# A change to a kernel

A Trainium2 kernel in raw Bass. Each change is traced through the code before it is run; then its result is given, and at the end why.

## The inputs

The reference program's inputs, by name, type and shape:

~~~text
x: float32 [16, 128, 256]
ctx_1024: float32 [16, 128, 256]
mask_BxS2_ff1: float32 [16, 128]
L0_xattn_Wq: float32 [256, 256]
L0_xattn_bq: float32 [256]
L0_xattn_Wk: float32 [256, 256]
L0_xattn_bk: float32 [256]
L0_xattn_Wv: float32 [256, 256]
L0_xattn_bv: float32 [256]
L0_xattn_Wo: float32 [256, 256]
L0_xattn_bo: float32 [256]
L0_ffn_Wr: float32 [256, 8]
L0_ffn_rb: float32 [8]
L0_ffn_W1: float32 [8, 256, 512]
L0_ffn_W2: float32 [8, 512, 256]
L0_ffn_W3: float32 [8, 256, 512]
L0_ffn_Ws1: float32 [256, 512]
L0_ffn_Ws2: float32 [512, 256]
L0_ffn_Ws3: float32 [256, 512]
L1_xattn_Wq: float32 [256, 256]
L1_xattn_bq: float32 [256]
L1_xattn_Wk: float32 [256, 256]
L1_xattn_bk: float32 [256]
L1_xattn_Wv: float32 [256, 256]
L1_xattn_bv: float32 [256]
L1_xattn_Wo: float32 [256, 256]
L1_xattn_bo: float32 [256]
L1_ffn_router_weight: float32 [16, 256]
L1_ffn_e_bias: float32 [16]
L1_ffn_gate_w: float32 [16, 128, 256]
L1_ffn_up_w: float32 [16, 128, 256]
L1_ffn_down_w: float32 [16, 256, 128]
L1_ffn_sh_gate_w: float32 [256, 256]
L1_ffn_sh_up_w: float32 [256, 256]
L1_ffn_sh_down_w: float32 [256, 256]
~~~

## The kernel

This version passes the check below. Parts that the changes do not touch are left out, as marked.

~~~python
from contextlib import ExitStack
import numpy as np
import concourse.bass as bass
from concourse import mybir
B, S, D = 16, 128, 256
HEADS, HD = 16, 16
P = 128
KT = D // P
BLK = 4
NBLK = B // BLK
TOK = B * S
N = BLK * S
GRP = 4
NG = HEADS // GRP
VW = 50
RING, RINGT = 6, 3
E0, E1 = 8, 16
TOP0, TOP1 = 2, 4
UNITS = 18
EPS = 1e-5
LOGIT_SCALE = 1.0 / 16.0
# ... lines 22 to 30 stand in the diff
    AX = mybir.AxisListType
    ds = bass.ds
    ctx = ExitStack()
    with ctx:
        def sb(stack, name, shape, dt):
            return stack.enter_context(nc.sbuf_tensor(name, shape, dt))
        def sem(name):
            return ctx.enter_context(nc.semaphore(name))
        xres = sb(ctx, "xres", [P, B, D], F32)
        xT_hi = sb(ctx, "xT_hi", [P, KT, TOK], F32R)
        xT_lo = sb(ctx, "xT_lo", [P, KT, TOK], F32R)
        ident = sb(ctx, "ident", [P, P], F32)
        stats = sb(ctx, "stats", [P, 2, BLK, 6], F32)
        meanvar = sb(ctx, "meanvar", [P, NBLK, BLK, 2], F32)
        std = sb(ctx, "std", [P, NBLK, BLK], F32)
        rstd = sb(ctx, "rstd", [P, NBLK, BLK], F32)
        shift = sb(ctx, "shift", [P, NBLK, BLK], F32)
# ... lines 48 to 54 stand in the diff
        bv_row = [sb(ctx, f"bv_row{l}", [P, D], F32) for l in range(2)]
        bo_row = [sb(ctx, f"bo_row{l}", [P, D], F32) for l in range(2)]
        NE, TOPS = [E0, E1], [TOP0, TOP1]
# ... lines 58 to 62 left out
        score = sb(ctx, "score", [P, B, EW], F32)
        taken = sb(ctx, "taken", [P, B, EW], F32)
        top8 = sb(ctx, "top8", [P, B, 8], F32)
        rt = [sb(ctx, f"rt{i}", [P, B, E1], F32) for i in range(2)]
        r1 = [sb(ctx, f"r1_{i}", [P, B, 4], F32) for i in range(4)]
        gate = sb(ctx, "gate", [P, UNITS, B], F32)
        place = sb(ctx, "place", [P, 2, B], I32)
        place_w = sb(ctx, "place_w", [P, 2, B], F32)
        at = ExitStack()
        ctx_raw = sb(at, "ctx_raw", [P, KT, N], F32)
        ctx_hi = sb(at, "ctx_hi", [P, KT, N], F32R)
        ctx_lo = sb(at, "ctx_lo", [P, KT, N], F32R)
        aw_hi = sb(at, "aw_hi", [P, 6, KT, D], F32R)
        aw_lo = sb(at, "aw_lo", [P, 6, KT, D], F32R)
        rope_b = sb(at, "rope_b", [P, 2, N], F32)
        qk = sb(at, "qk", [P, 2, N], F32)
        k_parts = sb(at, "k_parts", [P, 2, KT, N], F32R)
        kexp = [sb(at, f"kexp{i}", [P, 2, NG, GRP, S], F32R) for i in range(2)]
        v32 = sb(at, "v32", [P, 2, 2, D], F32)
        v_parts = sb(at, "v_parts", [P, BLK, HEADS, VW], BF16)
# ... lines 83 to 89 left out
        oT_hi = sb(at, "oT_hi", [P, KT, N], F32R)
        oT_lo = sb(at, "oT_lo", [P, KT, N], F32R)
        st = ExitStack()
# ... lines 93 to 100 stand in the diff
        w_hi = [sb(ft, f"w_hi{i}", [P, 1536], F32R) for i in range(2)]
        y_sb = sb(ft, "y_sb", [P, 2, 2, D], F32)
        w_lo = [sb(ft, f"w_lo{i}", [P, 1536], F32R) for i in range(2)]
# ... lines 104 to 118 stand in the diff
        pos = sb(ft, "pos", [P, B, E0], F32)
        pos1 = sb(ft, "pos1", [P, B, E0], F32)
        hit = sb(ft, "hit", [P, B, E0], F32)
        pair_pos = sb(ft, "pair_pos", [P, 2, B], F32)
        cmp_e = sb(ft, "cmp_e", [P, E0, E0], F32)
# ... lines 124 to 136 stand in the diff
        s_rope = sem("s_rope")
        s_wsplit = [sem(f"s_route_split{l}") for l in range(2)]
        def stage_sems(names, l):
            return {n: sem(f"{n}_{l}") for n in names}
        LN = {n: sem(n) for n in ("ln_stat", "ln_var", "ln_std", "ln_rstd", "ln_xn", "ln_T", "ln_hi", "ln_lo")}
        AT = [stage_sems(["aw_in0", "aw_in1", "kdma0", "kdma1", "aw_hi", "aw_lo", "ctx_in", "ctx_hi", "ctx_lo",
                          "proj", "qk", "qkhi", "qklo", "vps", "v32", "vhi", "vones", "vres", "vmid", "vlo",
                          "kzero", "score", "max", "sub", "exp", "pT", "phi", "plo", "pv", "ocopy", "oadd", "rden",
                          "o", "oT", "ohi", "olo", "wo", "xadd", "xbo"], l)
              for l in range(2)]
# ... lines 147 to 161 stand in the diff
        STEPS = 2 * NBLK
# ... lines 163 to 165 left out
            return it * (STEPS * J) + (ls * J + j)
# ... lines 167 to 182 stand in the diff
                sp.dma_start(bo_row[1][:], arow[1][1:2, :].to_broadcast([P, D])).then_inc(s_in, 16)
                for l in range(2):
                    sp.dma_start(route_w[l][:], rw[l]).then_inc(s_in, 16)
                    sp.dma_start(route_b[l][:], rrow[l].to_broadcast([P, NE[l]])).then_inc(s_in, 16)
            for l in range(2):
                a, f, J = AT[l], FF[l], JT[l]
                if l > 0:
                    sp.wait_ge(TS["ycopy"], TILES)
                    sp.dma_start(ctx_raw[:], ctxT[:, :, 0:N]).then_inc(a["ctx_in"], 16)
                for i, w in enumerate(W_ORDER[l]):
                    if l == 0 and i < 2:
                        continue
# ... lines 195 to 200 stand in the diff
                    sp.wait_ge(a["qklo"], n * 4 + 2)
                    for b in range(BLK):
                        if b >= 2:
                            sp.wait_ge(a["score"], n * GROUPS + (b - 1) * NG)
                        for g2 in range(2):
                            for j in range(GRP):
                                rows = slice(64 * g2 + HD * j, 64 * g2 + HD * (j + 1))
# ... lines 208 to 224 stand in the diff
                if l == 0:
                    sp.dma_start(sort_c[:], sort_in).then_inc(TS["const_in"], 16)
                    def tile_x(it, q):
                        j = it * 2 + q
                        if isinstance(it, int) and it == 0:
                            pass
                        else:
                            sp.wait_ge(TS["xT"], j - 1)
# ... lines 233 to 257 stand in the diff
                        sp.wait_ge(f["w_lo"], it * 2 + par - 1)
                        src = fw[l][ds(it * 2 + par, 1), :, :].rearrange("u p c -> p (u c)")
                        sp.dma_start(w_raw[:, par, 0:768 * J], src).then_inc(f[f"w_in{par}"], 16)
            sp.wait_ge(FF[1]["acc"], UNITS * NBLK * BLK)
            sp.dma_start(out.rearrange("b s d -> s b d"), xres[:]).then_inc(s_store, 16)
            sp.wait_ge(s_store, 16)
        @block.gpsimd
        def _(pool):
# ... lines 266 to 271 left out
            def split_unit(f, it, par, W):
# ... lines 273 to 276 left out
                pool.wait_ge(f["w_hi"], it * 2 + par + 1)
                nc.gpsimd.tensor_tensor(w_lo[par][:, 0:W], w_raw[:, par, 0:W],
                                        w_hi[par][:, 0:W].bitcast(F32), ALU.subtract).then_inc(f["w_lo"], 1)
            def context_low(a, m):
                pool.wait_ge(a["ctx_hi"], m + 1)
# ... lines 282 to 288 stand in the diff
                def tile_weights(j, h):
                    if j == 1:
                        pool.wait_ge(FF[0]["w_lo"], 2)
                    elif j > 1:
                        pool.wait_ge(TS["w_lo"], 2 * j + h - 3)
                    if j:
                        pool.wait_ge(TS["w_hi"], 2 * j + h - 1)
                    nc.gpsimd.indirect_dma_start(
                        out=w_raw4[2 * (j % 2) + h], out_offset=None, in_=fw[0].rearrange("u p c -> (u p) c"),
                        in_offset=bass.IndirectOffsetOnAxis(ap=w_idx[:, h, j:j + 1], axis=0),
# ... lines 299 to 336 stand in the diff
                pool.wait_ge(s_wsplit[l], 1)
                nc.gpsimd.tensor_tensor(route_wr[l][:, :, 1, :], route_w[l][:],
                                        route_wr[l][:, :, 0, :].bitcast(F32), ALU.subtract).then_inc(s_wsplit[l], 1)
            for l in range(2):
# ... lines 341 to 354 left out
                def rotate(m, i):
                    pool.wait_ge(s_rope, m * 8 + 2 * (i + 1))
                    nc.gpsimd.tensor_tensor(qk[:, i % 2, :], qk[:, i % 2, :], rope_b[:, i % 2, :], ALU.add).then_inc(a["qk"], 1)
                def outputs(n, build):
                    for c in range(2 * BLK):
# ... lines 360 to 364 left out
                        nc.gpsimd.tensor_tensor(dst, raw[:, :, 0:16], raw[:, :, 18:34], ALU.add).then_inc(a["oadd"], 1)
                        pool.wait_ge(a["oadd"], n * 16 + (2 * c + 1))
                        nc.gpsimd.tensor_tensor(dst, dst, raw[:, :, 34:50], ALU.add).then_inc(a["oadd"], 1)
                        pool.wait_ge(a["oadd"], n * 16 + (2 * c + 2))
# ... lines 369 to 390 stand in the diff
                    value_parts(n + 1)
# ... lines 392 to 401 left out
                        split_unit(f, it, par, 768 * JT[l])
# ... lines 403 to 418 stand in the diff
                                             ACT.Copy).then_inc(LN["ln_hi"], 1)
# ... lines 420 to 426 left out
            def tile_rows_high(it, q):
                act.wait_ge(TS["xT"], it * 2 + (q + 1))
                if not (isinstance(it, int) and it == 0):
                    act.wait_ge(TS["up"], it * 4 + (2 * q - 2))
                nc.scalar.activation(xsT_hi[:, q].rearrange("p k t -> p (k t)"), bank[4][:], ACT.Copy).then_inc(TS["xhi"], 1)
# ... lines 432 to 439 stand in the diff
                if s % 2 == 0 and more:
# ... lines 441 to 468 left out
            for l in range(2):
                a, f, J = AT[l], FF[l], JT[l]
                def weights_high(steps):
                    for i in steps:
                        act.wait_ge(a[f"aw_in{i % 2}"], 16 * (i // 2 + 1))
                        nc.scalar.activation(aw_hi[:, W_ORDER[l][i]].rearrange("p k d -> p (k d)"), aw_raw[:, i % 2, :],
                                             ACT.Copy).then_inc(a["aw_hi"], 1)
                def context_high(m):
                    act.wait_ge(a["ctx_in"], m * 16 + 16)
                    nc.scalar.activation(ctx_hi[:], ctx_raw[:], ACT.Copy).then_inc(a["ctx_hi"], 1)
                def unit_high(m, i):
                    if l == 1:
                        act.wait_ge(a["proj"], m * 4 + (i + 1))
                        if i >= 2:
                            act.wait_ge(a["qklo"], m * 4 + (i - 1))
                        nc.scalar.activation(qk[:, i % 2, :], bank[2 * (i % 2)][:], ACT.Identity,
                                             bias=bias_col[l][:, i:i + 1],
                                             scale=0.25 if i >= 2 else 1.0).then_inc(a["qk"], 1)
                    act.wait_ge(a["qk"], m * 4 + (i + 1))
                    dst = k_parts if i < 2 else q_parts
                    nc.scalar.activation(dst[:, 0, i % 2, :], qk[:, i % 2, :], ACT.Copy).then_inc(a["qkhi"], 1)
                def values_high(m):
                    for h in range(2):
                        act.wait_ge(a["v32"], m * 2 + (h + 1))
                        nc.scalar.activation(
                            v_parts[:, 2 * h:2 * h + 2].rearrange("p b h w -> p (b h) w")[:, :, 0:16],
                            v32[:, h].rearrange("p b (h d) -> p (b h) d", h=HEADS), ACT.Copy).then_inc(a["vhi"], 1)
# ... lines 496 to 513 left out
                def attend(n, build):
# ... lines 515 to 532 left out
                    for k in range(KT):
                        act.wait_ge(a["oT"], n * 2 + (k + 1))
                        nc.scalar.activation(oT_hi[:, k, :], bank[4 + k][:], ACT.Copy).then_inc(a["ohi"], 1)
# ... lines 536 to 563 stand in the diff
                nc.scalar.activation(logit[:, :, 0:E], prods[:, :, 0, :], ACT.Copy,
                                     scale=LOGIT_SCALE if l == 0 else 1.0).then_inc(RT["rcopy"], 1)
# ... lines 566 to 589 left out
        def _(dve):
            def ln_dve(m, ready):
                def statistics(n):
                    ready(n)
                    for t in range(BLK):
                        nc.vector.bn_stats(stats[:, n % 2, t, :], xres[:, BLK * n + t, :]).then_inc(LN["ln_stat"], 1)
                    for t in range(BLK):
                        dve.wait_ge(LN["ln_stat"], 4 * (NBLK * m + n) + t + 1)
                        nc.vector.bn_aggr(meanvar[:, n, t, :], stats[:, n % 2, t, :]).then_inc(LN["ln_var"], 1)
                def low(n):
                    for k in range(KT):
                        dve.wait_ge(LN["ln_hi"], 2 * (NBLK * m + n) + k + 1)
                        cols = slice(N * n, N * (n + 1))
                        nc.vector.tensor_tensor(xT_lo[:, k, cols], bank[2 * (n % 2) + k][:],
# ... lines 604 to 616 stand in the diff
            def route(l, f):
                E, K = NE[l], TOPS[l]
# ... lines 619 to 689 left out
            def sort_tokens(V, link, picked, weights):
                E = E0
# ... lines 692 to 695 left out
                V.tensor_copy(pick_bf[:, 0:B, :], picked).then_inc(TS["pick"], 1)
# ... lines 697 to 723 left out
                V.tensor_copy(w_idx[:], w_row[:]).then_inc(TS["idx"], 1)
# ... lines 725 to 733 left out
            def tile_step(it, s, ahead, more):
# ... lines 735 to 740 left out
                nc.vector.tensor_tensor(hid_lo[:, s % 2, 0, :], hid[:, s % 2, :],
                                        hid_hi[:, s % 2, 0, :].bitcast(F32),
                                        ALU.subtract).then_inc(TS["hlo"], 1)
# ... lines 744 to 760 stand in the diff
                    dve.wait_ge(f["y"], step_no(it, ls) * 2 + (sub // 2 + 1))
                    if not (first and ls < NBLK):
                        dve.wait_ge(f["acc"], (step_no(it, ls) - NBLK) * 4 + (sub + 1))
                    rows = xres[:, BLK * n + sub, :]
# ... lines 765 to 769 left out
            def experts(f, J, it, first, between=None):
                for ls in range(STEPS):
                    if between and ls >= STEPS - 2:
                        between(ls - (STEPS - 2))
                    for j in range(J):
# ... lines 775 to 784 left out
                        nc.vector.tensor_tensor(hid_lo[:, ls % 2, j, :], hid[:, r, :],
# ... lines 786 to 792 stand in the diff
            for l in range(2):
                a, f, J = AT[l], FF[l], JT[l]
                def weights_low(steps):
                    for i in steps:
                        w = W_ORDER[l][i]
                        dve.wait_ge(a["aw_hi"], i + 1)
                        nc.vector.tensor_tensor(aw_lo[:, w].rearrange("p k d -> p (k d)"), aw_raw[:, i % 2, :],
                                                aw_hi[:, w].rearrange("p k d -> p (k d)").bitcast(F32),
                                                ALU.subtract).then_inc(a["aw_lo"], 1)
# ... lines 802 to 814 left out
                def unit_low(m, i):
                    r, dst = i % 2, k_parts if i < 2 else q_parts
                    dve.wait_ge(a["qkhi"], m * 4 + (i + 1))
                    nc.vector.tensor_tensor(dst[:, 1, r, :], qk[:, r, :], dst[:, 0, r, :].bitcast(F32),
                                            ALU.subtract).then_inc(a["qklo"], 1)
                def values(m):
                    for h in range(2):
                        dve.wait_ge(a["vps"], m * 2 + (h + 1))
                        nc.vector.tensor_tensor(v32[:, h], bank[h][:].rearrange("p (b d) -> p b d", b=2),
                                                bv_row[l][:].unsqueeze(1).to_broadcast([P, 2, D]),
                                                ALU.add).then_inc(a["v32"], 1)
# ... lines 826 to 839 left out
                def attend(n, build):
# ... lines 841 to 864 left out
                    for h in range(2):
                        dve.wait_ge(a["wo"], n * 2 + (h + 1))
                        rows = xres[:, ds(n * BLK + 2 * h, 2), :] if not isinstance(n, int) else \
# ... lines 868 to 888 stand in the diff
                    attend(n, True)
                attend(NBLK - 1, False)
                ln_dve(2 * l + 1, lambda n: dve.wait_ge(a["xadd"], 2 * n + 2))
# ... lines 892 to 917 left out
        def _(pe):
# ... lines 919 to 971 left out
            def ranks():
# ... lines 973 to 976 left out
                for b in range(B):
                    last = nc.tensor.matmul(dst.rearrange("p (b e) -> p b e", e=E0)[:, b + 1:B + 1, :], ones_bf[:],
                                            pick_bf[:, b, :].unsqueeze(1).to_broadcast([P, B - b, E0]),
                                            start=False, stop=(b == B - 1))
# ... lines 981 to 986 stand in the diff
                    for c in range(2):
                        last = nc.tensor.transpose(bank[4][:, TILE * k + P * c:TILE * k + P * (c + 1)],
                                                   xs[:, q, c, P * k:P * (k + 1)], ident[:])
                last.then_inc(TS["xT"], 1)
# ... lines 991 to 1032 left out
            for l in range(2):
# ... lines 1034 to 1036 left out
                def unit(m, i, first):
# ... lines 1038 to 1043 left out
                    for c, w in enumerate(UNIT_W[l][i]):
                        def wt(part):
                            return lambda k: part[:, w, k, P * (i % 2):P * (i % 2 + 1)]
                        if i < 2:
                            right = (lambda k: ctx_hi[:, k, :], lambda k: ctx_lo[:, k, :])
                        else:
                            right = (lambda k: xT_hi[:, k, block_cols(m)], lambda k: xT_lo[:, k, block_cols(m)])
# ... lines 1051 to 1057 stand in the diff
                    for b in range(BLK):
                        rows = slice(P * b, P * (b + 1))
                        last = products(bank[b // 2][:, D * (b % 2):D * (b % 2 + 1)],
                                        (lambda k: ctx_hi[:, k, rows], lambda k: ctx_lo[:, k, rows]),
                                        (lambda k: aw_hi[:, V_W[l], k, :], lambda k: aw_lo[:, V_W[l], k, :]))
                        if b % 2:
                            last.then_inc(a["vps"], 1)
# ... lines 1065 to 1109 left out
                def attend(n, build):
# ... lines 1111 to 1133 left out
                    for b in range(BLK):
                        rows = slice(P * b, P * (b + 1))
                        last = products(bank[6 + b // 2][:, D * (b % 2):D * (b % 2 + 1)],
                                        (lambda k: oT_hi[:, k, rows], lambda k: oT_lo[:, k, rows]),
# ... lines 1138 to 1157 stand in the diff
                    attend(n, True)
                attend(NBLK - 1, False)
                E = NE[l]
                def router(n):
                    pe.wait_ge(LN["ln_lo"], 2 * (NBLK * (2 * l + 1) + n + 1))
                    if n == 0:
                        pe.wait_ge(s_wsplit[l], 2)
                    for t in range(BLK * n, BLK * (n + 1)):
                        rows = slice(P * t, P * (t + 1))
                        pairs = [(p[:, k, rows], k) for k in range(KT) for p in (xT_hi, xT_lo)]
                        for i, (p, k) in enumerate(pairs):
                            last = nc.tensor.matmul(bank[7][:, 2 * E * t:2 * E * (t + 1)], p,
                                                    route_wr[l][:, k].rearrange("p c e -> p (c e)"),
# ... lines 1171 to 1177 stand in the diff
                if l == 0:
# ... lines 1179 to 1199 left out
def kernel(**inputs):
# ... lines 1201 to 1210 left out
    arrays = {"x": a["x"]}
    arrays["ctxT"] = tiles(a["ctx_1024"].reshape(TOK, D).T)
# ... lines 1213 to 1221 left out
    for l in range(2):
# ... lines 1223 to 1228 left out
        arrays[f"ab{l}"] = np.concatenate([c.reshape(KT, P).T for c in cols], axis=1)
        arrays[f"arow{l}"] = np.stack([b["v"], b["o"]])
# ... lines 1231 to 1237 stand in the diff
    arrays["rrow1"] = a["L1_ffn_e_bias"].reshape(1, E1)
    def unit(linear, gated, out):
        return np.concatenate([flat(linear), flat(gated), flat(out)], axis=1)
# ... lines 1241 to 1250 left out
    arrays = {f"in_{k}": np.ascontiguousarray(v) for k, v in arrays.items()}
# ... lines 1252 to 1261 stand in the diff
~~~

## The check

Each version is built for the chip and then run in the instruction-level simulator with its race detector on. The run must end, and the outputs must be finite and agree with the reference within bounds. A version can fail by a data race, a semaphore race, a deadlock, NaN or inf, wrong values, a read of memory that it has not written, or a refusal by the build. The simulator fills memory that was never written with NaN and refuses most reads of bytes that still belong to an earlier tile. The race detector takes semaphore waits and drains, with what follows from them, as order. Queue order serves between TensorE's matmuls and transposes, except in the row-tile case below; on another engine it does not order a compute instruction's write after an earlier compute instruction's read, whatever the distance. It also counts as data races, when nothing orders them, two engines on one PSUM bank and 32-partition quadrant, reads included; two matmuls from different row tiles of one tiling mode into one bank and quadrant; and two Pool instructions in which different Q7 cores both read or both write the same 16 partitions, the cores being counted from each operand's start partition. A wait on an engine's compute instruction covers its earlier compute instructions. Most reads of SBUF or PSUM bytes last written under another tensor's name are refused, padding included.

## Change 1, to the kernel above

~~~diff
--- before.py
+++ after.py
@@ -22,9 +22,10 @@
 ROUTE_SCALE = 2.5
 TILE = 256
 TILES = (TOK * TOP0 + E0 * (TILE - 1)) // TILE
+XW = D + 2
 SHARED = UNITS - 2
 BIG = 3.3895313892515355e38
-def program(nc, x, ctxT, maskrow, tab_in, ident_in, aw, ab, arow, rw, rrow, fw, sort_in, sorted_x, sorted_y, out):
+def program(nc, x, ctxT, maskrow, tab_in, ident_in, aw, ab, arow, rw, rrow, fw, sort_in, empty_in, sorted_x, summed, out):
     F32, F32R = mybir.dt.float32, mybir.dt.float32r
     F16, BF16, I32 = mybir.dt.float16, mybir.dt.bfloat16, mybir.dt.int32
     ALU, ACT = mybir.AluOpType, mybir.ActivationFunctionType
@@ -48,7 +49,7 @@
         eps_col = sb(ctx, "eps_col", [P, 1], F32)
         zero_col = sb(ctx, "zero_col", [P, 1], F32)
         rope_tab = sb(ctx, "rope_tab", [P, 2, 2, S], F32)
-        zero_row = sb(ctx, "zero_row", [P, D], F32)
+        empty_row = sb(ctx, "empty_row", [P, 2, XW], F32)
         first_row = sb(ctx, "first_row", [P, P], BF16)
         mask_b = sb(ctx, "mask_b", [P, B * S], BF16)
         bias_col = [sb(ctx, f"bias_col{l}", [P, 8], F32) for l in range(2)]
@@ -93,8 +94,8 @@
         prob = sb(st, "prob", [P, RING, N], F32)
         st.close()
         xn = sb(at, "xn", [P, 2, BLK, D], F32)
+        mask_f = xn[0:1].rearrange("p a b d -> p (a b d)")
         aw_raw = sb(at, "aw_raw", [P, 2, KT * D], F32)
-        mask_f = xn[0:1].rearrange("p a b d -> p (a b d)")
         at.close()
         ft = ExitStack()
         w_raw = sb(ft, "w_raw", [P, 4, 1536], F32)
@@ -104,15 +105,15 @@
         w_hi4 = [sb(ft, f"w_hi{i}", [P, 1536], F32R) for i in (2, 3)] + w_hi
         w_lo4 = [sb(ft, f"w_lo{i}", [P, 1536], F32R) for i in (2, 3)] + w_lo
         w_raw4 = [w_raw[:, i, :] for i in (2, 3, 0, 1)]
-        xs = sb(ft, "xs", [P, 2, 2, D], F32)
+        xs = sb(ft, "xs", [P, 2, 2, XW], F32)
         xsT_hi = sb(ft, "xsT_hi", [P, 2, KT, TILE], F32R)
         xsT_lo = sb(ft, "xsT_lo", [P, 2, KT, TILE], F32R)
         act_sb = sb(ft, "act_sb", [P, 2, N], F32)
         hid = sb(ft, "hid", [P, 2, N], F32)
-        xn_all = sb(ft, "xn_all", [P, B, D], F32)
+        xn_all = sb(ft, "xn_all", [P, B, XW], F32)
         hid_hi = sb(ft, "hid_hi", [P, 2, 2, N], F32R)
         hid_lo = sb(ft, "hid_lo", [P, 2, 2, N], F32R)
-        sort_c = sb(ft, "sort_c", [P, P + E0 + E0 * E0 + TILES + 1], F32)
+        sort_c = sb(ft, "sort_c", [P, P + E0 + E0 * E0 + TILES + 1 + B], F32)
         before_bf = sb(ft, "before_bf", [P, P], BF16)
         ones_bf = sb(ft, "ones_bf", [P, P], BF16)
         pick_bf = sb(ft, "pick_bf", [P, B + 1, E0], BF16)
@@ -124,13 +125,16 @@
         ntile = sb(ft, "ntile", [P, 3, E0], F32)
         cmp_t = sb(ft, "cmp_t", [P, TILES, E0], F32)
         of_tile = sb(ft, "of_tile", [P, TILES], F32)
+        tile_to = sb(ft, "tile_to", [P, TILES, 2], I32)
+        tile_w = sb(ft, "tile_w", [P, TILES, 2], F32)
         w_row = sb(ft, "w_row", [P, 2, TILES], F32)
         w_idx = sb(ft, "w_idx", [P, 2, TILES], I32)
         ft.close()
         bank = [ctx.enter_context(nc.psum_tensor(f"bank{i}", [P, 512], F32)) for i in range(8)]
         s_in = sem("s_in")
+        s_ident = sem("s_ident")
         s_first = sem("s_first")
-        s_x = sem("s_x")
+        s_x = [sem(f"s_x{n}") for n in range(NBLK)]
         s_store = sem("s_store")
         s_set = sem("s_set")
         s_vset = sem("s_vset")
@@ -147,15 +151,16 @@
         FF = [stage_sems(["w_in0", "w_in1", "w_hi", "w_lo", "up", "act", "hid", "hhi", "hlo", "y", "acc",
                           "route"], l) for l in range(2)]
         RT = {n: sem(n) for n in ("rlog", "rcopy", "rfun_in", "rfun")}
-        TS = stage_sems(["const_in", "const", "pick", "rank", "idx", "xzero", "scatter", "w_in0", "w_in1", "w_hi", "w_lo",
+        TS = stage_sems(["const_in", "const", "pick", "rank", "idx", "xzero", "label", "scatter", "tlabel", "w_in0", "w_in1", "w_hi", "w_lo",
                          "x_in0", "x_in1", "xT", "xhi", "xlo", "up", "act", "hid", "hhi", "hlo", "down", "ycopy",
-                         "y_out0", "y_out1", "back0", "back1", "back2", "back3", "add"], "tile")
+                         "y_out0", "y_out1", "add"], "tile")
+        NSORT = P + E0 + E0 * E0 + TILES + 1
         PAIRS = TILES // 2
         NW = [6, 4]
         JT = [2, 1]
         V_W, O_W = [4, 2], [5, 3]
-        W_ORDER = [[2, 3, 4, 0, 1, 5], [1, 2, 0, 3]]
-        KV_WEIGHTS = [3, 2]
+        W_ORDER = [[2, 3, 0, 1, 4, 5], [1, 2, 0, 3]]
+        KV_WEIGHTS = 2
         UNIT_W = [[(2, 3), (2, 3), (0, 1), (0, 1)], [(1,), (1,), (0,), (0,)]]
         GROUPS = BLK * NG
         HALF = UNITS // 2
@@ -167,16 +172,20 @@
         block = ctx.enter_context(nc.Block())
         @block.sync
         def _(sp):
+            for n in range(NBLK):
+                sp.dma_start(xres[:, BLK * n:BLK * (n + 1), :],
+                             x[BLK * n:BLK * (n + 1)].rearrange("b s d -> s b d")).then_inc(s_x[n], 16)
+                if n == 0:
+                    sp.dma_start(ident[:], ident_in).then_inc(s_ident, 16)
             sp.dma_start(ctx_raw[:], ctxT[:, :, 0:N]).then_inc(AT[0]["ctx_in"], 16)
             sp.dma_start(aw_raw[:, 0, :], aw[0][:, W_ORDER[0][0], :]).then_inc(AT[0]["aw_in0"], 16)
             sp.dma_start(aw_raw[:, 1, :], aw[0][:, W_ORDER[0][1], :]).then_inc(AT[0]["aw_in1"], 16)
             sp.dma_start(rope_tab[:], tab_in).then_inc(s_first, 16)
             sp.dma_start(bias_col[0][:], ab[0]).then_inc(s_first, 16)
             sp.dma_start(bv_row[0][:], arow[0][0:1, :].to_broadcast([P, D])).then_inc(s_first, 16)
-            sp.dma_start(xres[:], x.rearrange("b s d -> s b d")).then_inc(s_x, 16)
-            sp.dma_start(ident[:], ident_in).then_inc(s_in, 16)
-            sp.dma_start(mask_f, maskrow).then_inc(s_in, 16)
             def later_constants():
+                sp.wait_ge(LN["ln_lo"], 2 * NBLK)
+                sp.dma_start(mask_f, maskrow).then_inc(s_in, 16)
                 sp.dma_start(bo_row[0][:], arow[0][1:2, :].to_broadcast([P, D])).then_inc(s_in, 16)
                 sp.dma_start(bias_col[1][:], ab[1]).then_inc(s_in, 16)
                 sp.dma_start(bv_row[1][:], arow[1][0:1, :].to_broadcast([P, D])).then_inc(s_in, 16)
@@ -195,6 +204,12 @@
                     if i >= 2:
                         sp.wait_ge(a["aw_lo"], i - 1)
                     sp.dma_start(aw_raw[:, i % 2, :], aw[l][:, w, :]).then_inc(a[f"aw_in{i % 2}"], 16)
+                    if l == 1 and i == 1:
+                        for q in range(2):
+                            sp.wait_ge(TS[f"y_out{q}"], 32 * ((TILES + 1 - q) // 2))
+                        for n in range(NBLK):
+                            src = summed[1 + N * n:1 + N * (n + 1), :].rearrange("(b s) d -> s b d", s=S)
+                            sp.dma_start(xn_all[:, BLK * n:BLK * (n + 1), 0:D], src).then_inc(s_x[n], 16)
                 if l == 0:
                     later_constants()
                 def keys(n):
@@ -208,17 +223,22 @@
                                 src = k_parts[rows, :, :, b * S:(b + 1) * S]
                                 dst = kexp[b % 2][rows, :, g2::2, j, :]
                                 sp.dma_start(dst.bitcast(F32), src.bitcast(F32)).then_inc(a[f"kdma{b % 2}"], 16)
-                if l == 0:
-                    sp.wait_ge(s_set, 6)
-                    for i in range(2):
-                        dst = sorted_x.rearrange("(p i r) d -> i p r d", p=P, i=2)[i]
-                        sp.dma_start(dst, zero_row[:].unsqueeze(1).to_broadcast([P, TILES, D])).then_inc(TS["xzero"], 16)
                 sp.wait_ge(a["kzero"], 2)
                 with sp.Fori(0, NBLK - 1) as n:
                     sp.wait_ge(a["ctx_lo"], n + 1)
                     sp.dma_start(ctx_raw[:], ctxT[:, :, ds(n * N + N, N)]).then_inc(a["ctx_in"], 16)
                     keys(n)
                 keys(NBLK - 1)
+                if l == 0:
+                    sp.dma_start(empty_row[:], empty_in).then_inc(TS["const_in"], 16)
+                    sp.wait_ge(TS["const_in"], 16)
+                    for c in range(2):
+                        dst = sorted_x.rearrange("(t c p) d -> c p t d", c=2, p=P)[c]
+                        src = empty_row[:, c, :].unsqueeze(1).to_broadcast([P, TILES, XW])
+                        sp.dma_start(dst, src).then_inc(TS["xzero"], 16)
+                    dst = summed[1:1 + TOK + TILE, :].rearrange("(p r) d -> p r d", p=P)
+                    src = empty_row[:, 0, 0:D].unsqueeze(1).to_broadcast([P, (TOK + TILE) // P, D])
+                    sp.dma_start(dst, src).then_inc(TS["xzero"], 16)
                 sp.wait_ge(a["xadd"], 2 * NBLK)
                 for par in range(2):
                     sp.dma_start(w_raw[:, par, 0:768 * J], fw[l][par + (0 if l else SHARED), :, :]).then_inc(f[f"w_in{par}"], 16)
@@ -233,25 +253,14 @@
                         rows = sorted_x[ds(j * TILE, TILE), :] if not isinstance(it, int) else \
                             sorted_x[j * TILE:(j + 1) * TILE, :]
                         sp.dma_start(xs[:, q], rows.rearrange("(c p) d -> p c d", p=P)).then_inc(TS[f"x_in{q}"], 16)
-                    def tile_y(it, q):
-                        j = it * 2 + q
-                        sp.wait_ge(TS["ycopy"], j + 1)
-                        rows = sorted_y[ds(j * TILE, TILE), :] if not isinstance(it, int) else \
-                            sorted_y[j * TILE:(j + 1) * TILE, :]
-                        sp.dma_start(rows.rearrange("(c p) d -> p c d", p=P), y_sb[:, q]).then_inc(TS[f"y_out{q}"], 16)
                     sp.wait_ge(TS["scatter"], 16 * 2 * B)
                     tile_x(0, 0)
                     tile_x(0, 1)
-                    with sp.Fori(0, PAIRS - 1) as it:
-                        for q in range(2):
-                            tile_x(it + 1, q)
-                            tile_y(it, q)
+                    with sp.Fori(0, PAIRS - 1) as pair:
+                        tile_x(pair + 1, 0)
+                        tile_x(pair + 1, 1)
                     if TILES % 2:
                         tile_x(PAIRS, 0)
-                    for q in range(2):
-                        tile_y(PAIRS - 1, q)
-                    if TILES % 2:
-                        tile_y(PAIRS, 0)
                     continue
                 with sp.Fori(1, HALF) as it:
                     for par in range(2):
@@ -282,7 +291,7 @@
                 nc.gpsimd.tensor_tensor(ctx_lo[:], ctx_raw[:], ctx_hi[:].bitcast(F32),
                                         ALU.subtract).then_inc(a["ctx_lo"], 1)
             def sorting():
-                pool.wait_ge(TS["const_in"], 16)
+                pool.wait_ge(TS["const_in"], 32)
                 nc.gpsimd.tensor_copy(before_bf[:], sort_c[:, 0:P]).then_inc(TS["const"], 1)
                 nc.gpsimd.memset(ones_bf[:], 1.0).then_inc(TS["const"], 1)
                 pool.wait_ge(TS["idx"], 1)
@@ -299,38 +308,50 @@
                         bounds_check=2 * E0 * P - 1, oob_is_err=True).then_inc(TS[f"w_in{h}"], 16)
                 for h in range(2):
                     tile_weights(0, h)
-                pool.wait_ge(TS["xzero"], 32)
+                pool.wait_ge(TS["xzero"], 48)
                 pool.wait_ge(LN["ln_xn"], 2 * B)
-                for b in range(B):
-                    for r in range(2):
+                nc.gpsimd.tensor_copy(xn_all[:, :, D], sort_c[:, NSORT:NSORT + B]).then_inc(TS["label"], 1)
+                for r in range(2):
+                    if r:
+                        pool.wait_ge(TS["scatter"], 16 * B)
+                    nc.gpsimd.tensor_copy(xn_all[:, :, D + 1], place_w[:, r, :]).then_inc(TS["label"], 1)
+                    pool.wait_ge(TS["label"], r + 2)
+                    for b in range(B):
                         nc.gpsimd.indirect_dma_start(
                             out=sorted_x, out_offset=bass.IndirectOffsetOnAxis(ap=place[:, r, b:b + 1], axis=0),
                             in_=xn_all[:, b, :], in_offset=None,
                             bounds_check=TILES * TILE - 1, oob_is_err=True).then_inc(TS["scatter"], 16)
-                for j in range(1, TILES):
-                    for h in range(2):
-                        tile_weights(j, h)
-                for q in range(2):
-                    pool.wait_ge(TS[f"y_out{q}"], 16 * ((TILES + 1 - q) // 2))
-                pool.wait_ge(TS["scatter"], 16 * 2 * B)
-                for b in range(B):
-                    n = b // BLK
-                    if b == BLK:
-                        context_low(AT[1], 0)
-                    for r in range(2):
-                        if n >= 2:
-                            pool.wait_ge(TS["add"], 8 * (n - 2) + 2 * (b % BLK) + r + 1)
+                def tile_labels(j):
+                    number = xs[:, j % 2, :, D]
+                    pool.wait_ge(TS[f"x_in{j % 2}"], 16 * (j // 2 + 1))
+                    nc.gpsimd.tensor_tensor(tile_w[:, j, :], xs[:, j % 2, :, D + 1], zero_col[:].to_broadcast([P, 2]),
+                                            ALU.subtract).then_inc(TS["tlabel"], 1)
+                    nc.gpsimd.tensor_tensor(tile_to[:, j, :], number, zero_col[:].to_broadcast([P, 2]),
+                                            ALU.subtract).then_inc(TS["tlabel"], 1)
+                def tile_sum(j):
+                    pool.wait_ge(TS["ycopy"], j + 1)
+                    pool.wait_ge(TS["tlabel"], 2 * j + 2)
+                    if j:
+                        pool.wait_ge(TS[f"y_out{(j - 1) % 2}"], 32 * ((j - 1) // 2 + 1))
+                    for c in range(2):
                         nc.gpsimd.indirect_dma_start(
-                            out=xn_all[:, 8 * (n % 2) + 2 * (b % BLK) + r, :], out_offset=None, in_=sorted_y,
-                            in_offset=bass.IndirectOffsetOnAxis(ap=place[:, r, b:b + 1], axis=0),
-                            bounds_check=TILES * TILE - 1, oob_is_err=True).then_inc(TS[f"back{n}"], 16)
+                            out=summed, out_offset=bass.IndirectOffsetOnAxis(ap=tile_to[:, j, c:c + 1], axis=0),
+                            in_=y_sb[:, j % 2, c, :], in_offset=None, bounds_check=TOK + TILE, oob_is_err=True,
+                            compute_op=ALU.add).then_inc(TS[f"y_out{j % 2}"], 16)
+                tile_labels(0)
+                for j in range(1, TILES + 3):
+                    if j < TILES:
+                        for h in range(2):
+                            tile_weights(j, h)
+                        tile_labels(j)
+                    if j >= 3:
+                        tile_sum(j - 3)
             nc.gpsimd.memset(first_row[:], 0.0).then_inc(s_set, 1)
             nc.gpsimd.memset(mask_b[:], 0.0).then_inc(s_set, 1)
             nc.gpsimd.memset(eps_col[:], EPS).then_inc(s_set, 1)
             nc.gpsimd.memset(zero_col[:], 0.0).then_inc(s_set, 1)
             pool.wait_ge(s_set, 4)
             nc.gpsimd.memset(first_row[0:1, :], 1.0).then_inc(s_set, 1)
-            nc.gpsimd.memset(zero_row[:], 0.0).then_inc(s_set, 1)
             def split_routers():
               for l in range(2):
                 nc.gpsimd.tensor_copy(route_wr[l][:, :, 0, :], route_w[l][:]).then_inc(s_wsplit[l], 1)
@@ -369,22 +390,18 @@
                         pool.wait_ge(a["rden"], n * 8 + (c + 1))
                         nc.gpsimd.tensor_tensor(dst, dst, rden[:, c % 2].unsqueeze(2).to_broadcast([P, 8, HD]),
                                                 ALU.mult).then_inc(a["o"], 1)
+                nc.gpsimd.memset(v_parts[:, :, :, HD:HD + 2], 1.0).then_inc(a["vones"], 1)
+                for i in range(2):
+                    nc.gpsimd.memset(kexp[i][:].bitcast(F32), 0.0).then_inc(a["kzero"], 1)
                 if l == 0:
                     context_low(a, 0)
-                if l == 0:
-                    rotate(0, 0)
-                    rotate(0, 1)
-                nc.gpsimd.memset(v_parts[:, :, :, HD:HD + 2], 1.0).then_inc(a["vones"], 1)
+                    for i in range(4):
+                        rotate(0, i)
                 value_parts(0)
                 if l == 0:
-                    for i in range(2):
-                        nc.gpsimd.memset(kexp[i][:].bitcast(F32), 0.0).then_inc(a["kzero"], 1)
-                    pool.wait_ge(s_in, 16 * 10)
+                    pool.wait_ge(s_in, 16 * 9)
                     split_routers()
                 add_bias(2 * l, bo_row[l], a)
-                if l == 0:
-                    rotate(0, 2)
-                    rotate(0, 3)
                 with pool.Fori(0, NBLK - 1) as n:
                     context_low(a, n + 1)
                     outputs(n, True)
@@ -403,16 +420,20 @@
         @block.scalar
         def _(act):
             def ln_act(m, xn_of=lambda n, t: xn[:, n % 2, t, :]):
+                def deviation(n):
+                    act.wait_ge(LN["ln_var"], 4 * (NBLK * m + n) + 4)
+                    nc.scalar.activation(std[:, n, :], meanvar[:, n, :, 1], ACT.Sqrt,
+                                         bias=eps_col[:]).then_inc(LN["ln_std"], 1)
+                deviation(0)
                 for n in range(NBLK + 1):
                     if n < NBLK:
-                        act.wait_ge(LN["ln_var"], 4 * (NBLK * m + n) + 4)
-                        nc.scalar.activation(std[:, n, :], meanvar[:, n, :, 1], ACT.Sqrt,
-                                             bias=eps_col[:]).then_inc(LN["ln_std"], 1)
                         act.wait_ge(LN["ln_rstd"], 2 * (NBLK * m + n) + 2)
                         for t in range(BLK):
                             nc.scalar.activation(xn_of(n, t), xres[:, BLK * n + t, :], ACT.Identity,
                                                  bias=shift[:, n, t:t + 1],
                                                  scale=rstd[:, n, t:t + 1]).then_inc(LN["ln_xn"], 1)
+                    if n + 1 < NBLK:
+                        deviation(n + 1)
                     for k in range(KT if n else 0):
                         act.wait_ge(LN["ln_T"], 2 * (NBLK * m + n) + k - 1)
                         nc.scalar.activation(xT_hi[:, k, N * (n - 1):N * n], bank[2 * ((n - 1) % 2) + k][:],
@@ -432,8 +453,12 @@
             def tile_out(it, q):
                 act.wait_ge(TS["down"], it * 4 + (2 * q + 2))
                 if not (isinstance(it, int) and it == 0):
-                    act.wait_ge(TS[f"y_out{q}"], it * 16)
-                nc.scalar.activation(y_sb[:, q].rearrange("p c d -> p (c d)"), bank[5 + q][:], ACT.Copy).then_inc(TS["ycopy"], 1)
+                    act.wait_ge(TS[f"y_out{q}"], it * 32)
+                j = it * 2 + q
+                for c in range(2):
+                    w = tile_w[:, j, c:c + 1] if isinstance(it, int) else tile_w[:, ds(j, 1), c]
+                    last = nc.scalar.activation(y_sb[:, q, c, :], bank[5 + q][:, D * c:D * (c + 1)], ACT.Copy, scale=w)
+                last.then_inc(TS["ycopy"], 1)
             def tile_step(it, s, ahead, more, first):
                 act.wait_ge(TS["up"], it * 4 + (s + 1))
                 nc.scalar.activation(act_sb[:, s % 2, :], bank[2 * (s % 2) + 1][:], ACT.Silu).then_inc(TS["act"], 1)
@@ -536,28 +561,32 @@
                     if build:
                         for g in range(NG):
                             exps(n + 1, g)
-                context_high(0)
-                weights_high(range(KV_WEIGHTS[l]))
-                unit_high(0, 0)
-                unit_high(0, 1)
-                values_high(0)
-                weights_high(range(KV_WEIGHTS[l], NW[l]))
-                if l == 1:
-                    for i in range(2):
-                        flat = kexp[i][:].rearrange("p c g h t -> p (c g h t)")
-                        nc.scalar.activation(flat, zero_col[:].to_broadcast([P, 2 * NG * GRP * S]),
-                                             ACT.Copy).then_inc(AT[1]["kzero"], 1)
-                ln_act(2 * l)
-                if l == 1:
+                if l == 0:
+                    ln_act(0)
+                    context_high(0)
+                    weights_high(range(4))
+                    unit_high(0, 0)
+                    weights_high(range(4, NW[0]))
+                    for i in range(1, 4):
+                        unit_high(0, i)
+                    values_high(0)
+                else:
+                    context_high(0)
+                    weights_high(range(KV_WEIGHTS))
+                    unit_high(0, 0)
+                    unit_high(0, 1)
+                    values_high(0)
+                    weights_high(range(KV_WEIGHTS, NW[1]))
+                    ln_act(2)
                     act.wait_ge(s_vset, 2)
-                unit_high(0, 2)
-                unit_high(0, 3)
+                    unit_high(0, 2)
+                    unit_high(0, 3)
                 for g in range(NG):
                     exps(0, g)
                 with act.Fori(0, NBLK - 1) as n:
                     attend(n, True)
                 attend(NBLK - 1, False)
-                ln_act(2 * l + 1, (lambda n, t: xn[:, n % 2, t, :]) if l else (lambda n, t: xn_all[:, BLK * n + t, :]))
+                ln_act(2 * l + 1, (lambda n, t: xn[:, n % 2, t, :]) if l else (lambda n, t: xn_all[:, BLK * n + t, 0:D]))
                 act.wait_ge(RT["rlog"], l + 1)
                 E = NE[l]
                 prods = bank[7][:, 0:B * 2 * E].rearrange("p (b c e) -> p b c e", b=B, c=2)
@@ -604,13 +633,13 @@
                                                 xT_hi[:, k, cols].bitcast(F32), ALU.subtract).then_inc(LN["ln_lo"], 1)
                 statistics(0)
                 for n in range(NBLK):
-                    if n + 1 < NBLK:
-                        statistics(n + 1)
                     dve.wait_ge(LN["ln_std"], (NBLK * m + n) + 1)
                     nc.vector.reciprocal(rstd[:, n, :], std[:, n, :]).then_inc(LN["ln_rstd"], 1)
                     dve.wait_ge(LN["ln_rstd"], 2 * (NBLK * m + n) + 1)
                     nc.vector.scalar_tensor_tensor(out=shift[:, n, :], in0=meanvar[:, n, :, 0], scalar=-1.0,
                                                    in1=rstd[:, n, :], op0=ALU.mult, op1=ALU.mult).then_inc(LN["ln_rstd"], 1)
+                    if n + 1 < NBLK:
+                        statistics(n + 1)
                     if n >= 1:
                         low(n - 1)
                 low(NBLK - 1)
@@ -744,17 +773,10 @@
                 if ahead:
                     tile_weights_low(it + s // 2, (s + 2) % 4)
             def tiles_back(n):
-                dve.wait_ge(TS[f"back{n}"], 16 * 2 * BLK)
-                for t in range(BLK):
-                    for r in range(2):
-                        if r:
-                            dve.wait_ge(TS["add"], 8 * n + 2 * t + 1)
-                        rows = xres[:, BLK * n + t, :]
-                        nc.vector.scalar_tensor_tensor(
-                            out=rows, in0=xn_all[:, 8 * (n % 2) + 2 * t + r, :],
-                            scalar=place_w[:, r, BLK * n + t:BLK * n + t + 1], in1=rows,
-                            op0=ALU.mult, op1=ALU.add).then_inc(TS["add"], 1)
-                dve.wait_ge(TS["add"], 8 * n + 8)
+                dve.wait_ge(s_x[n], 32)
+                rows = xres[:, BLK * n:BLK * (n + 1), :]
+                nc.vector.tensor_tensor(rows, xn_all[:, BLK * n:BLK * (n + 1), 0:D], rows, ALU.add).then_inc(TS["add"], 1)
+                dve.wait_ge(TS["add"], n + 1)
             def acc(f, it, ls, subs, first):
                 par, n = divmod(ls, NBLK)
                 for sub in subs:
@@ -786,7 +808,7 @@
                                                 hid_hi[:, ls % 2, j, :].bitcast(F32),
                                                 ALU.subtract).then_inc(f["hlo"], 1)
             def first_constants():
-                dve.wait_ge(s_in, 16 * 10)
+                dve.wait_ge(s_in, 16 * 9)
                 dve.wait_ge(s_set, 4)
                 nc.vector.tensor_scalar(mask_b[0:1, :], mask_f, 1.0, -BIG, ALU.not_equal, ALU.mult).then_inc(s_vset, 1)
                 nc.vector.tensor_scalar(bias_col[1][:, 2:4], bias_col[1][:, 2:4], 0.25, None, ALU.mult).then_inc(s_vset, 1)
@@ -868,21 +890,31 @@
                             xres[:, n * BLK + 2 * h:n * BLK + 2 * h + 2, :]
                         nc.vector.tensor_tensor(rows, bank[6 + h][:].rearrange("p (b d) -> p b d", b=2), rows,
                                                 ALU.add).then_inc(a["xadd"], 1)
-                weights_low(range(KV_WEIGHTS[l]))
-                if l == 0:
+                if l == 0:
+                    ln_dve(0, lambda n: dve.wait_ge(s_x[n], 16))
+                    weights_low(range(4))
                     dve.wait_ge(s_first, 16 * 3)
-                for i in range(2):
-                    unit_build(0, i)
-                    unit_low(0, i)
-                values(0)
-                weights_low(range(KV_WEIGHTS[l], NW[l]))
-                if l == 0:
+                    for i in range(4):
+                        unit_build(0, i)
+                        unit_low(0, i)
+                        if i == 0:
+                            weights_low(range(4, NW[0]))
+                    values(0)
                     first_constants()
-                    dve.wait_ge(s_x, 16)
-                ln_dve(2 * l, tiles_back if l else lambda n: None)
-                for i in range(2, 4):
-                    unit_build(0, i)
-                    unit_low(0, i)
+                else:
+                    dve.wait_ge(a["ctx_hi"], 1)
+                    nc.vector.tensor_tensor(ctx_lo[:], ctx_raw[:], ctx_hi[:].bitcast(F32),
+                                            ALU.subtract).then_inc(a["ctx_lo"], 1)
+                    weights_low(range(KV_WEIGHTS))
+                    for i in range(2):
+                        unit_build(0, i)
+                        unit_low(0, i)
+                    values(0)
+                    weights_low(range(KV_WEIGHTS, NW[1]))
+                    ln_dve(2, tiles_back)
+                    for i in range(2, 4):
+                        unit_build(0, i)
+                        unit_low(0, i)
                 for g in range(NG):
                     shifted(0, g)
                 with dve.Fori(0, NBLK - 1) as n:
@@ -981,6 +1013,7 @@
                 last.then_inc(TS["rank"], 1)
             def tile_turn(it, q):
                 pe.wait_ge(TS[f"x_in{q}"], it * 16 + 16)
+                pe.wait_ge(TS["tlabel"], it * 4 + (2 * q + 2))
                 if not (isinstance(it, int) and it == 0 and q == 0):
                     pe.wait_ge(TS["xlo"], it * 2 + q)
                 for k in range(KT):
@@ -1051,7 +1084,7 @@
                         last = products(bank[2 * (i % 2) + c][:], (wt(aw_hi), wt(aw_lo)), right)
                     last.then_inc(a["proj"], 1)
                 def values(m):
-                    if isinstance(m, int) and m == 0:
+                    if l == 1 and isinstance(m, int) and m == 0:
                         pe.wait_ge(a["qk"], 1)
                     else:
                         pe.wait_ge(a["qk"], m * 4 + 3)
@@ -1138,20 +1171,30 @@
                                         (lambda k: aw_hi[:, O_W[l], k, :], lambda k: aw_lo[:, O_W[l], k, :]))
                         if b % 2:
                             last.then_inc(a["wo"], 1)
-                pe.wait_ge(a["aw_lo"], KV_WEIGHTS[l])
-                unit(0, 0, True)
-                unit(0, 1, True)
-                values(0)
-                pe.wait_ge(a["v32"], 2)
-                pe.wait_ge(a["qk"], 2)
-                pe.wait_ge(s_in, 16 * 10)
-                ln_pe(2 * l)
-                pe.wait_ge(LN["ln_lo"], 2 * NBLK * (2 * l + 1))
-                pe.wait_ge(a["aw_lo"], NW[l])
-                pe.wait_ge(s_vset, 2)
+                if l == 0:
+                    pe.wait_ge(s_ident, 16)
+                    ln_pe(0)
+                    pe.wait_ge(LN["ln_lo"], 2 * NBLK)
+                    for i in range(4):
+                        pe.wait_ge(a["aw_lo"], 4 if i >= 2 else 2)
+                        unit(0, i, True)
+                    pe.wait_ge(a["aw_lo"], NW[0])
+                    values(0)
+                else:
+                    pe.wait_ge(a["aw_lo"], KV_WEIGHTS)
+                    unit(0, 0, True)
+                    unit(0, 1, True)
+                    values(0)
+                    pe.wait_ge(a["v32"], 2)
+                    pe.wait_ge(a["qk"], 2)
+                    ln_pe(2)
+                    pe.wait_ge(LN["ln_lo"], 2 * NBLK * 3)
+                    pe.wait_ge(a["aw_lo"], NW[1])
+                    unit(0, 2, True)
+                    unit(0, 3, True)
+                if l == 1:
+                    pe.wait_ge(s_vset, 2)
                 pe.wait_ge(s_set, 5)
-                unit(0, 2, True)
-                unit(0, 3, True)
                 for g in range(NG):
                     scores(0, g)
                 with pe.Fori(0, NBLK - 1) as n:
@@ -1171,7 +1214,7 @@
                                                     start=(i == 0), stop=(i == len(pairs) - 1))
                     if n == NBLK - 1:
                         last.then_inc(RT["rlog"], 1)
-                ln_pe(2 * l + 1, (lambda n, t: xn[:, n % 2, t, :]) if l else (lambda n, t: xn_all[:, BLK * n + t, :]),
+                ln_pe(2 * l + 1, (lambda n, t: xn[:, n % 2, t, :]) if l else (lambda n, t: xn_all[:, BLK * n + t, 0:D]),
                       router)
                 up(l, f, J, 0, 0, True)
                 pe.wait_ge(RT["rfun"], l + 1)
@@ -1231,7 +1274,10 @@
     ahead = np.triu(np.ones((P, P), np.float32), 1)
     rows = [np.arange(E0) * TILE, (np.arange(E0)[None, :] < np.arange(E0)[:, None]).reshape(-1), np.arange(TILES)]
     arrays["sort"] = np.concatenate([ahead, np.tile(np.concatenate(rows).astype(np.float32), (P, 1)),
-                                     np.arange(P, dtype=np.float32)[:, None]], axis=1)
+                                     np.arange(P, dtype=np.float32)[:, None],
+                                     1 + np.arange(TOK, dtype=np.float32).reshape(B, P).T], axis=1)
+    arrays["empty"] = np.zeros((P, 2, XW), np.float32)
+    arrays["empty"][:, :, D] = 1 + TOK + np.arange(TILE).reshape(2, P).T
     arrays["rw0"] = tiles(a["L0_ffn_Wr"])
     arrays["rw1"] = tiles(a["L1_ffn_router_weight"].T)
     arrays["rrow0"] = a["L0_ffn_rb"].reshape(1, E0)
@@ -1252,10 +1298,10 @@
     ap = {k[3:]: nc.dram_tensor(k, v.shape, _mybir.dt.from_np(v.dtype), kind="ExternalInput").ap()
           for k, v in arrays.items()}
     out = nc.dram_tensor("out_x", (B, S, D), _mybir.dt.float32, kind="ExternalOutput").ap()
-    sorted_x, sorted_y = (nc.dram_tensor(f"sorted_{n}", (TILES * TILE, D), _mybir.dt.float32, kind="Internal").ap()
-                          for n in "xy")
+    sorted_x = nc.dram_tensor("sorted_x", (TILES * TILE, XW), _mybir.dt.float32, kind="Internal").ap()
+    summed = nc.dram_tensor("summed", (1 + TOK + TILE, D), _mybir.dt.float32, kind="Internal").ap()
     program(nc, ap["x"], ap["ctxT"], ap["maskrow"], ap["tab"], ap["ident"],
             [ap["aw0"], ap["aw1"]], [ap["ab0"], ap["ab1"]], [ap["arow0"], ap["arow1"]],
-            [ap["rw0"], ap["rw1"]], [ap["rrow0"], ap["rrow1"]], [ap["fw0"], ap["fw1"]], ap["sort"], sorted_x, sorted_y, out)
+            [ap["rw0"], ap["rw1"]], [ap["rrow0"], ap["rrow1"]], [ap["fw0"], ap["fw1"]], ap["sort"], ap["empty"], sorted_x, summed, out)
     r = run_bass_kernel_spmd(nc, [arrays], core_ids=[0])
     return r.results[0]["out_x"]
~~~

### Trace

1. The hunks, in the diff's order.
 - Constants and `program`: `XW = D + 2`, `sorted_y` gives way to `summed`, `empty_in` is new.
 - SBUF: `zero_row` becomes `empty_row` [P,2,258]; `xs` and `xn_all` widen to 258; `sort_c` gains 16 columns; `tile_to` and `tile_w` are new in `ft`.
 - Semaphores: `s_ident`, four `s_x`, `label`, `tlabel`; `back*` is gone.
 - SP: x comes in four parts, the mask waits for LN 0, fills move after the keys, `tile_y` goes, and `summed` is read back at l=1.
 - Pool: labels, accumulating scatters, reordered `kexp` memsets and rotations.
 - ACT and DVE: LN 0 comes first at l=0, deviations and statistics are reordered, `tile_out` scales, `tiles_back` is one add.
 - PE: new l=0 order, a `tlabel` wait, and `s_vset` only at l=1.
 - Host: label columns and DRAM shapes.

2. Counts. `TILES` = 6136//256 = 23 and `PAIRS` = 11. `sort_c` is 128+8+64+23+1+16 = 240 wide; `NSORT` = 224, so 224:240 is in range. `s_in` loses ident: mask, bo0, bias1, bv1, bo1 and two router pairs make 9, matching `16 * 9` on Pool and DVE.

3. Labels. Real rows carry 1..2048 and empty rows 2049..2304. `summed` has 2305 rows and `bounds_check=TOK + TILE` is 2304, so every index is legal. Could one scatter name a row twice? A tile belongs to one expert and holds a token once; padding position r has label 2049+r. The Trainium skill's DMA page says repeated indices in one accumulate lose additions; none repeat here.

4. Fills. `"(t c p) d -> c p t d"` writes label half c to each tile's half c. `summed[1:2305]` is 18 rows per partition, zeroed. Three DMAs give 48, and Pool waits `xzero` 48. Is `const_in` shared unsafely? SP waits 16 before issuing `sort_c`, and Pool waits 32. Row 0 of `summed` is never read.

5. Scatter. Pool waits `LN["ln_xn"], 2 * B`, copies column D, then weights for r=0 and waits `label` 2. For r=1 it waits `scatter` 256 before rewriting column D+1, then `label` 3. Reads of the first round are finished. Whether `place_w` is written before `idx` stands in left-out lines.

6. Tile labels. For j=0 Pool waits `x_in0` 16; j=12 waits 112; j=22 waits 192. The refill of `xs[:, q]` waits `xT` j-1, and PE waits `tlabel` 2j+2 before raising `xT`, so the refill also follows Pool's reads, and no later increment can meet Pool's wait. The SBUF inputs and int32 output of the Pool subtract keep full partitions, and values to 2304 are exact.

7. Accumulates. `tile_sum(j)` waits for both DMAs of j-1: j=1 waits `y_out0` 32, j=12 waits `y_out1` 192, j=22 waits `y_out1` 352. The two halves of one tile name distinct rows. The Trainium skill's DMA page warns that overlapping accumulates to the same bytes lose writes; the previous-tile wait closes that. ACT waits `it * 32` before reusing `y_sb[:, q]`, which is the full count for tile j-2. SP's final waits are 384 and 352, right for 12 even and 11 odd tiles.

8. Does the lag of three deadlock? `tile_out(j)` needs `tile_sum(j-2)`, issued at Pool trip j+1 after `tile_weights(j+1)` and `tile_labels(j+1)`. Those need w_hi of tile j, whose DVE counterpart is placed one tile ahead, and `xT` of tile j-1. Both precede `tile_out(j)`. The last trip j=25 issues sum 22. No cycle appears in the printed lines.

9. `tile_w` reaches ACT through `tlabel` to PE, `xT`, and `down`. `tile_w[:, ds(j, 1), c]` is [P,1], a legal pointer scale. `ycopy` sits on the second activation and covers the first.

10. Late `ft` reads at l=1. After `ycopy` 23 SP writes `ctx_raw` and both `aw_raw` halves before waiting `y_out`. `tile_sum(22)` still reads `y_sb` and `tile_to`. From the start of `ft`: `w_raw` 24576, two `w_hi` to 36864, `y_sb` to 40960. In `at`, `aw_lo` ends at 36864 and `rope_b` covers 36864 to 40960; layer 1 takes q and k straight from `bank` by activation, so nothing printed writes there.

11. `tile_to`: `xs` ends at 81952, `hid` at 98336, `xn_all` at 114848, `hid_lo` at 131232; small tensors put `tile_to` at about 135840 to 136032. Does `aw_raw` cover it? `v_parts` ends at 96512, lines 83 to 89 are unprinted, then `oT` 8192 and `xn` 8192. Overlap needs those lines to hold roughly 18.8 to 23.1 KB. This cannot be settled; if so, the `aw_raw` DMA races with the offset read of `tile_sum(22)`.

12. Readback. `s_x[n]` gets its second 16 after `y_out` completes; `tiles_back(n)` waits 32 and then `add` n+1. Pool's l=1 `kexp` memset covers 53248 to 86016, clear of `y_sb`; the weights and `xs` there were consumed before `ycopy` 23.

13. LN order. ACT does deviation 0, xn 0, deviation 1; DVE does statistics(1) after the shift of block 0. Block 3 waits `ln_var` 16 after DVE's statistics(3), which follow shift 2. `xn` slot n%2 is rewritten only after ACT has passed `ln_T` of n-2. No cycle.

14. l=0 projections. W_ORDER [2,3,0,1,4,5] matches aw_lo waits 2, 4, 6. SP's `aw_lo` waits are met by DVE `weights_low(range(4))` after LN; 4 and 5 are split after unit 0. `values` now waits `qk` 3, releasing banks 0 and 1. Does `unit(0, 2, True)` wait for unit 0's bank readers? Lines 1038 to 1043 decide and are left out.

15. The mask. Its DMA waits `ln_lo` 8, after all transposes of `xn`. At l=0 PE no longer waits `s_vset`; that is sound only if layer 0's scores do not read `mask_b`, and the score lines are left out. The condition matches `bias_col[1]`, also a layer 1 operand. The `prob` write after DVE's `mask_f` read relies on unprinted waits.

16. Space: `empty_row` adds 1040 bytes and `ft` grows little; the total cannot be formed.

17. Weighing. Every printed count, index and semaphore chain closes. The riskiest new access is the accumulate into `summed`, closed by `pool.wait_ge(TS[f"y_out{(j - 1) % 2}"], 32 * ((j - 1) // 2 + 1))`. Open remain, among others, `tile_to` under `aw_raw`, the unit bank wait and the layer 0 mask; each would be a data race. The forecast is a narrow pass.

Verdict before the run: it passes the check (chance of passing: 56 in 100).

### Result

The version was refused by the build.

~~~text
AssertionError: tensor_tensor on nc.gpsimd: an integer subtract needs in0, in1 and out of one dtype, got dt.float32, dt.float32 and dt.int32 (neuron-cc: NCC_EBIR028 "Integer TensorTensor operation subtract requires matching dtypes for all operands"); convert first, or use nc.vector.tensor_tensor
  line 273, in program: @block.gpsimd
  line 414, in _: sorting()
  line 341, in sorting: tile_labels(0)
  line 329, in tile_labels: nc.gpsimd.tensor_tensor(tile_to[:, j, :], number, zero_col[:].to_broadcast([P, 2]),
~~~

## Trying a fix

The message refuses line 329, the second `nc.gpsimd.tensor_tensor` of the new `tile_labels`, reached from `tile_labels(0)` at line 341. That call subtracts `zero_col`, F32, from `number`, which is column D of `xs`, also F32, and writes `tile_to`, declared I32. An integer output makes the subtract an integer one, which on the Pool engine needs one dtype for both inputs and the output. Step 6 of the trace judged only the partitions and the exactness of this call. The other new subtract writes `tile_w`, F32 throughout, and is legal. A repair has to turn labels up to 2304 into int32 offsets on an operation that converts. A Pool `tensor_copy` does that in place, as `before_bf` is already converted, and it leaves the engine, the `x_in` wait and the two `tlabel` increments per tile as they are.

~~~diff
--- before.py
+++ after.py
@@ -327,6 +327,5 @@
                     nc.gpsimd.tensor_tensor(tile_w[:, j, :], xs[:, j % 2, :, D + 1], zero_col[:].to_broadcast([P, 2]),
                                             ALU.subtract).then_inc(TS["tlabel"], 1)
-                    nc.gpsimd.tensor_tensor(tile_to[:, j, :], number, zero_col[:].to_broadcast([P, 2]),
-                                            ALU.subtract).then_inc(TS["tlabel"], 1)
+                    nc.gpsimd.tensor_copy(tile_to[:, j, :], number).then_inc(TS["tlabel"], 1)
                 def tile_sum(j):
                     pool.wait_ge(TS["ycopy"], j + 1)
~~~

The copy has one input and converts whole numbers no larger than 2304, so the offsets are exact and the dtype rule of the subtract no longer applies. Shapes are [P, 2] on both sides, no space is added, and `tlabel` still gains 2 per tile for PE and `tile_sum`. The build stopped early, so later faults may have been hidden: `tile_to` under `aw_raw`, the bank waits of `unit`, and the accumulating scatter. These keep the forecast moderate. Chance of passing: 66 in 100.

The patched version read memory that it had not written, or went out of bounds.

~~~text
RuntimeError: Attempt to read data for sbuf tensor tile_to (id: 100) accessed memory that's potentially conflicting with
  - aw_raw (line 37, 
~~~

### A second try, on top of the first

The first fault is gone: the build passed, and one that it hid now shows, the overlap that step 11 left open. The message refuses a read of `tile_to` in bytes that conflict with `aw_raw`; it is cut inside the parenthesis that follows `aw_raw`. `tile_to` sits in `ft`, whose bytes `at` reuses. `tile_sum(22)` starts on `ycopy` 23, and its scatters read `tile_to` as offsets. SP waits for the same `ycopy` count and then writes both halves of `aw_raw`; its `y_out` waits follow only at `i == 1`. So the likely read is that of a last tile, overtaken by the layer 1 weights. The offsets need bytes outside that overlay. Allocation in `ctx` gives them and keeps the weight loads early, which moving the waits would not. `tile_w` goes along, since it would otherwise slide down into the vacated bytes.

~~~diff
--- before.py
+++ after.py
@@ -70,4 +70,6 @@
         place = sb(ctx, "place", [P, 2, B], I32)
         place_w = sb(ctx, "place_w", [P, 2, B], F32)
+        tile_to = sb(ctx, "tile_to", [P, TILES, 2], I32)
+        tile_w = sb(ctx, "tile_w", [P, TILES, 2], F32)
         at = ExitStack()
         ctx_raw = sb(at, "ctx_raw", [P, KT, N], F32)
@@ -126,6 +128,4 @@
         cmp_t = sb(ft, "cmp_t", [P, TILES, E0], F32)
         of_tile = sb(ft, "of_tile", [P, TILES], F32)
-        tile_to = sb(ft, "tile_to", [P, TILES, 2], I32)
-        tile_w = sb(ft, "tile_w", [P, TILES, 2], F32)
         w_row = sb(ft, "w_row", [P, 2, TILES], F32)
         w_idx = sb(ft, "w_idx", [P, 2, TILES], I32)
~~~

In `ctx` both tensors keep their bytes through the whole kernel, so no tensor of `at` can take them. The move adds 368 bytes before padding to `ctx` and takes as many from `ft`; the total cannot be formed exactly but should fit. `w_row` and `w_idx` slide down, yet are read only before `ycopy` 23. The late read of `y_sb` lies under `rope_b`, which layer 1 leaves alone in printed lines. The bank waits and the layer 0 mask stay open. Chance of passing: 70 in 100.

The patched version passed the check.

The run confirms that the float32 subtract into `tile_w`, the converting copy into `tile_to` and the two tensors in `ctx` pass together; it was not run on a chip. The patch cures both faults, adds no wait and keeps the early weight loads, at 368 bytes more in `ctx`. That the refused read was of a last tile stays an inference. Moving `tile_w` was a precaution: ACT's printed reads of it precede `ycopy` 23.

## Why change 1 failed

The build's message gives the rule that decides the first case: on the Pool engine, a subtract with an integer output takes one dtype for both inputs and the output. Before the change, the printed conversion to an index was a `V.tensor_copy`, which has no second input to match.

The second run shows a case of another rule: an offset tensor is an input of its scatter, so its bytes must not pass to another tensor before the scatter has read them, and a wait for the DMA's completion is enough to show that. `ycopy` shows that ACT has filled `y_sb`, not that the scatter has read its offsets. Before the change, the indirect DMAs that moved tile data took their offsets from `place` in `ctx`, and `tile_y` used no offset tensor. The weight gathers took theirs from `w_idx` in `ft`, but the tiles need those weights before `ycopy` 23, so the early `aw_raw` loads met no pending offset read.

On a chip. The build refuses this version, so no program exists and nothing reaches a chip.

The trace in hindsight. Step 6 went wrong. It says "The SBUF inputs and int32 output of the Pool subtract keep full partitions, and values to 2304 are exact." It saw the int32 output, then tested only partitions and exactness, although the declarations showed float32 inputs. The Trainium skill's GPSIMD page describes the exact integer add only for operands of one 32-bit integer dtype; that the mixed subtract is refused comes from the message.

Step 11 held: it named `tile_to` under `aw_raw` and the layer 1 DMA against `tile_sum(22)`, and left the overlap open because it rests on lines 83 to 89. The run after the first try showed the conflict between these two tensors. The patched version holds `tile_to` in `ctx`, outside both reused regions. Step 17 listed this among three open points and still forecast a narrow pass.

To carry over. When a change adds a Pool `tensor_tensor` that also serves to convert, compare the dtypes of both inputs and the output; an integer output from float32 inputs is refused for subtract. When it adds an indirect DMA, check that nothing takes over the bytes of its offset tensor before that DMA has read them; its completion shows that it has.
